# A change to a kernel

A Trainium2 kernel in raw Bass. Each change is traced through the code before it is run; then its result is given, and at the end why.

## The inputs

The reference program's inputs, by name, type and shape:

~~~text
x: float32 [8, 256, 256]
ctx_1024: float32 [8, 120, 256]
L0_attn_Wq: float32 [256, 1024]
L0_attn_Wk: float32 [256, 1024]
L0_attn_Wv: float32 [256, 1024]
L0_attn_Wo: float32 [1024, 256]
L0_attn_bo: float32 [256]
L0_xattn_Wq: float32 [256, 256]
L0_xattn_Wk: float32 [256, 256]
L0_xattn_Wv: float32 [256, 256]
L0_xattn_gru_wih: float32 [768, 256]
L0_xattn_gru_whh: float32 [768, 256]
L0_xattn_gru_bih: float32 [768]
L0_xattn_gru_bhh: float32 [768]
L0_xattn_slot_norm_w: float32 [256]
L0_xattn_input_norm_w: float32 [256]
L0_ffn_gate_w: float32 [256, 8]
L0_ffn_gate_b: float32 [8]
L0_ffn_sh_w1: float32 [256, 1024]
L0_ffn_sh_b1: float32 [1024]
L0_ffn_sh_w2: float32 [1024, 256]
L0_ffn_sh_b2: float32 [256]
L0_ffn_ew1: float32 [8, 256, 1024]
L0_ffn_eb1: float32 [8, 1024]
L0_ffn_ew2: float32 [8, 1024, 256]
L0_ffn_eb2: float32 [8, 256]
~~~

## The kernel

This version passes the check below. Parts that the changes do not touch are left out, as marked.

~~~python
import itertools
from contextlib import ExitStack
import concourse.bass as bass
from concourse import mybir
F32 = mybir.dt.float32
F16 = mybir.dt.float16
BF16 = mybir.dt.bfloat16
U32 = mybir.dt.uint32
I32 = mybir.dt.int32
ALU = mybir.AluOpType
ACT = mybir.ActivationFunctionType
AX = mybir.AxisListType.X
P = 128
WS = 64.0
# ... lines 15 to 20 left out
HILO = ((0, 0), (0, 1), (1, 0))
def split_matmuls(pe, out, pairs, first=True, last=True, **kw):
    products = [(w[i], x[j]) for w, x in pairs for i, j in HILO]
    for n, (w, x) in enumerate(products):
        mm = pe.matmul(out, w, x, start=first and n == 0, stop=last and n == len(products) - 1, **kw)
    return mm
def decoder_layer(nc, a, out):
    PE, SC, VE, PO, SY = nc.tensor, nc.scalar, nc.vector, nc.gpsimd, nc.sync
    NB, S, D = a["x"].shape
    M = a["ctx_1024"].shape[1]
    INNER = a["L0_attn_Wq"].shape[1]
    HD = 64
    E, _, I = a["L0_ffn_ew1"].shape
    T = NB * S
    NT, DC, IC = T // P, D // P, I // P
    PAIRS = INNER // P
    ITEMS = NB * PAIRS
    DOUBLES = PAIRS // 2
    STAGES = NB * DOUBLES
    G3 = 3 * D
    GT = 512
    NG = T // GT
    BG = GT // S
    ITERS = 3
    STEPS = ITERS * NG
    TG = GT // P
    NTILE = 2 * T // P + E - 1
    SCALE = float(HD) ** -0.5
    XSCALE = float(D) ** -0.5
    top = ExitStack()
    with top:
        def sb(ctx, name, shape, dt=F32):
            return ctx.enter_context(nc.sbuf_tensor(name, shape, dt))
        def sem(name):
            return top.enter_context(nc.semaphore(name))
        STAGED = 3
        ps = top.enter_context(nc.psum_tensor("ps", [P, 8, 512], F32))
        ident = sb(top, "ident", [P, P])
        ones = sb(top, "ones", [P, P])
        one_f16 = sb(top, "one_f16", [P, 1], F16)
# ... lines 61 to 66 left out
        xT = sb(top, "xT", [P, NG, 2, DC, GT], F16)
        slots = sb(top, "slots", [P, NG, DC, GT])
        sw = sb(top, "sw", [P, 8 * I], F16)
        xg = sb(top, "xg", [P, 2, D + 2])
        gw = sb(top, "gw", [P, DC, E])
        gwh = [sb(top, f"gw_{i}", [P, DC, E], F16) for i in range(2)]
# ... lines 73 to 84 left out
        def batch_xT(i, b):
            return xT[:, b * S // GT, i, :, b * S % GT:b * S % GT + S]
        def part(t, at, n, dt=F32):
            v = t if t.dtype == dt else t.bitcast(dt)
            size = 2 if dt == F16 else 4
            return v[:, at // size:at // size + n]
        sw_flat = sw[:, :]
        slots_flat = slots[:, :, :, :].rearrange("p g c t -> p (g c t)")
# ... lines 93 to 97 left out
        halves = nc.dram_tensor("halves", [PIECES, P, 2 * I], F16, kind="Internal").ap()
# ... lines 99 to 122 left out
        wn = [part(sw_flat, 6 * I * i, 6 * D).rearrange("p (g n) -> p g n", n=D) for i in range(2)]
        wk, wq = (part(sw_flat, 12 * I + 2 * I * i, DC * D).rearrange("p (c n) -> p c n", c=DC) for i in range(2))
        wv = part(slots_flat, 4 * NB * D, DC * D).rearrange("p (c n) -> p c n", c=DC)
        ctxt = part(slots_flat, 0, NB * D).rearrange("p (b n) -> p b n", b=NB)
        xw_in = sem("xw_in")
        NLOAD = 10
        def context_loads():
# ... lines 130 to 141 left out
            for n, (dst, src) in enumerate(loads):
                SY.dma_start(dst, src, allow_slow_non_contiguous=n >= 6).then_inc(xw_in, 16)
        held = ExitStack()
        whh = [sb(held, f"whh{i}", [P, DC, G3], F16) for i in range(2)]
        kq = [sb(held, f"kq{i}", [P, DC, NB * M], F16) for i in range(2)]
        b_tz = sb(held, "b_tz", [P, 6])
        snw = sb(held, "snw", [P, DC])
        ssc = sb(held, "ssc", [P, NB])
        rc = sb(held, "rc", [P, NB])
        wst = [sb(held, f"wst{i}", [P, DC * INNER]) for i in range(4)]
        wqkv = [sb(held, f"wqkv{i}", [P, DC, 3, INNER], F16) for i in range(2)]
        wihT = part(wst[0], 0, DC * G3).rearrange("p (c n) -> p c n", c=DC)
        sqc = part(wst[1], 0, D)
        wb = part(wst[2], 0, DC * G3).rearrange("p (c n) -> p c n", c=DC)
        wa = part(wst[2], 4 * DC * G3, DC * D).rearrange("p (c n) -> p c n", c=DC)
        pnT = part(wst[3], 0, DC * NB * M).rearrange("p (c n) -> p c n", c=DC)
        wbh = [part(wst[0], 2 * DC * G3 * i, DC * G3, F16).rearrange("p (c n) -> p c n", c=DC) for i in range(2)]
        pnh = [part(wst[1], 2 * DC * NB * M * i, DC * NB * M, F16).rearrange("p (c n) -> p c n", c=DC) for i in range(2)]
        vw = [w[:, :, :, :].rearrange("p c k n -> p (c k n)").rearrange("p (b n) -> p b n", b=NB) for w in wqkv]
# ... lines 161 to 163 left out
        half = NB * M // 2
        TURNS, CONTEXTS, FOLDS, KEYS = 6, 10, 14, 18
        SHARES_MADE = KEYS + 2 * (NG - 1)
        VW_SHARES = 2 * NB
        def prep_tensor(n):
# ... lines 169 to 180 left out
            elif n < CONTEXTS:
                ch, k = (n - TURNS) // 2, (n - TURNS) % 2
                if n == TURNS:
                    PE.wait_ge(c_scaled, NB)
                for at in range(NB // 2):
                    mm = PE.transpose(bank[:, at * M:at * M + M], ctxt[0:M, k * NB // 2 + at, ch * P:ch * P + P],
# ... lines 187 to 210 left out
        def prep_scalar(n, bank):
            SC.wait_ge(xw_mm, n + 1)
            SC.copy(slots[:, (n - KEYS) // 2, (n - KEYS) % 2, :], ps[:, bank, :]).then_inc(h_out, 1)
        def prep_vector(n):
            bank = ps[:, 6, :]
            VE.wait_ge(xw_mm, n + 1)
            if n < TURNS:
# ... lines 218 to 225 left out
                else:
                    VE.tensor_scalar(cols(whh[0]), src, WS, None, ALU.mult).then_inc(xw_hi, 1)
                    VE.wait_ge(xw_hi, s + 1)
                    VE.scalar_tensor_tensor(cols(whh[1]), src, WS, cols(whh[0]), ALU.mult,
                                            ALU.subtract).then_inc(xw_out, 1)
# ... lines 231 to 241 left out
            else:
                d, k = (n - FOLDS) // 2, (n - FOLDS) % 2
                m = slice(k * half, (k + 1) * half)
                VE.tensor_scalar(kq[0][:, d, m], bank[:, 0:half], snw[:, d:d + 1], None, ALU.mult).then_inc(xw_hi, 1)
                VE.wait_ge(xw_hi, 5 + n - FOLDS + 1)
                VE.scalar_tensor_tensor(kq[1][:, d, m], bank[:, 0:half], snw[:, d:d + 1], kq[0][:, d, m], ALU.mult,
                                        ALU.subtract).then_inc(xw_out, 1)
        def context_biases():
# ... lines 250 to 254 left out
            VE.tensor_scalar(snw[:, :], nw[:, 1, :], XSCALE * WS, None, ALU.mult).then_inc(bias_done, 1)
            VE.wait_ge(bias_done, 4)
        def context_squares(b):
            if b == 0:
                SC.wait_ge(xw_in, 16 * NLOAD)
                SC.wait_ge(w_lo, 10)
            else:
                SC.wait_ge(c_sq, b)
            SC.activation(sqc[0:M, :], ctxt[0:M, b, :], ACT.Square, accum_out=ssc[0:M, b:b + 1]).then_inc(c_sq, 1)
        def context_mean():
            VE.wait_ge(c_sq, NB)
            VE.tensor_scalar(ssc[0:M, :], ssc[0:M, :], 1.0 / D, RMS_EPS, ALU.mult, ALU.add).then_inc(c_eps, 1)
        def context_root():
            PO.wait_ge(c_eps, 1)
            PO.tensor_tensor(rc[0:M, :], ssc[0:M, :], powh[0:M, 0:NB], ALU.pow).then_inc(c_made, 1)
        def context_scale(b):
            VE.wait_ge(c_made, 1)
            VE.tensor_scalar(ctxt[0:M, b, :], ctxt[0:M, b, :], rc[0:M, b:b + 1], None, ALU.mult).then_inc(c_scaled, 1)
        FOLDED = [(wb, wbh, r, slice(0, G3), WS) for r in range(DC)] + [
            (pnT, pnh, r, slice(k * half, (k + 1) * half), 1.0) for k in range(2) for r in range(DC)]
        FOLDED_AT = {26: (0,), 27: (1,), 28: (2,), 29: (3, 4), 30: (5,)}
        def folded_high(q):
            src, parts, r, cols, scale = FOLDED[q]
            if q == 0:
                PO.wait_ge(xw_out, FOLDS)
            PO.tensor_scalar(parts[0][:, r, cols], src[:, r, cols], scale, None, ALU.mult).then_inc(c_made, 1)
        def folded_low(q):
            src, parts, r, cols, scale = FOLDED[q]
            VE.wait_ge(c_made, 1 + q + 1)
            VE.scalar_tensor_tensor(parts[1][:, r, cols], src[:, r, cols], scale, parts[0][:, r, cols], ALU.mult,
                                    ALU.subtract).then_inc(xw_out, 1)
        def vw_bank(i):
            return (6, 0, 2, 3, 1, 2, 3, 1, 0)[i] if i <= 2 * 4 else i % 4
        def vw_tensor(i):
            b, k = i // 2, i % 2
            before = [q for q in range(i) if vw_bank(q) == vw_bank(i)]
            if before:
                PE.wait_ge(vw_lo, before[-1] + 1)
            elif i == 0:
# ... lines 294 to 300 stand in the diff
                PE.wait_ge(o_hi, STAGES)
                PE.wait_ge(o_lo, STAGES)
            rows, cols = slice(b * M, (b + 1) * M), slice(k * 3 * P, (k + 1) * 3 * P)
            mm = split_matmuls(PE, ps[0:M, vw_bank(i), 0:3 * P], [
                ([pnh[h][:, r, rows] for h in range(2)], [wbh[h][:, r, cols] for h in range(2)]) for r in range(DC)])
            mm.then_inc(vw_mm, 1)
        def vw_part(i, h):
            return vw[h][0:M, i // 2, i % 2 * 3 * P:(i % 2 + 1) * 3 * P]
        def vw_high(i):
            SC.wait_ge(vw_mm, i + 1)
            SC.copy(vw_part(i, 0), ps[0:M, vw_bank(i), 0:3 * P]).then_inc(vw_hi, 1)
        def vw_low(i):
            VE.wait_ge(vw_hi, i + 1)
            VE.tensor_tensor(vw_part(i, 1), ps[0:M, vw_bank(i), 0:3 * P], vw_part(i, 0), ALU.subtract).then_inc(vw_lo, 1)
        sh = [[part(wst[2 + g], 2 * DC * GT * i, DC * GT, F16).rearrange("p (c n) -> p c n", c=DC) for i in range(2)]
              for g in range(2)]
        sq = part(wst[2], 4 * DC * GT, DC * GT).rearrange("p (c n) -> p c n", c=DC)
        sqs = part(wst[3], 4 * DC * GT, GT)
# ... lines 319 to 332 left out
        def high_part(n):
# ... lines 334 to 339 left out
            SC.copy(sh[n % NG][0][:, :, :], slots[:, n % NG, :, :]).then_inc(h_hi, 1)
# ... lines 341 to 373 left out
        def low_part(n):
# ... lines 375 to 377 left out
            VE.tensor_tensor(sh[n % NG][1][:, :, :], slots[:, n % NG, :, :], sh[n % NG][0][:, :, :],
                             ALU.subtract).then_inc(h_lo, 1)
        def mean_square(n):
            VE.wait_ge(ss_mm, n + 1)
            if n >= 1:
                VE.wait_ge(r_pow, n)
            VE.tensor_scalar(msq[:, :], ps[:, 6, 0:TG], 1.0 / (D if n < WHOLE else D * SQ_UP), RMS_EPS, ALU.mult,
                             ALU.add).then_inc(r_msq, 1)
        def slot_root(n):
            PO.wait_ge(r_msq, meaned(n))
            if n >= 1:
                PO.wait_ge(rb_mm, n)
            PO.tensor_tensor(rms[:, :], msq[:, :], powh[:, 0:TG], ALU.pow).then_inc(r_pow, 1)
        p_out = [sem(f"p_out{u}") for u in range(STAGED)]
        with ExitStack() as c:
# ... lines 393 to 399 stand in the diff
            oT = [sb(c, f"oT{i}", [P, PAIRS, S], F16) for i in range(2)]
            nmx, den, rden = ([sb(c, f"{k}{u}", [P, 4, 2]) for u in range(2)] for k in ("nmx", "den", "rden"))
            bst = sb(c, "bst", [P, 2, 6])
            mv = sb(c, "mv", [P, 2, 2])
            ve = sb(c, "ve", [P, 2])
            rstd = sb(c, "rstd", [P, 2])
            warm = sb(c, "warm", [P, 1])
            piece = [sb(c, f"piece{u}", [P, I]) for u in range(STAGED)]
            parted = [sb(c, f"parted{u}", [P, 2 * I], F16) for u in range(STAGED)]
            bo_in = sem("bo_in")
            p_in = [sem(f"p_in{u}") for u in range(STAGED)]
            p_hi, p_lo = sem("p_hi"), sem("p_lo")
            w_in = [sem(f"w_in{i}") for i in range(4)]
            x_in = [sem(f"x_in{i}") for i in range(3)]
            w_rest, w_hi, w_lo, bo_added = sem("w_rest"), sem("w_hi"), sem("w_lo"), sem("bo_added")
# ... lines 415 to 421 stand in the diff
            nc.all_engine_barrier()
            FIRST, LAST = -2, STAGES
            X_EARLY = 2
            SHARES = PAIRS // 2
            WQ, WK, WV, WO = range(4)
            FIRST_COLS = INNER // 2
            CUTS = ((WQ, 0), (WK, 0), (WV, 0), (WQ, 1), (WK, 1), (WV, 1), (WO, 0), (WO, 1), (WO, 2), (WO, 3))
            HIGH_AT = {-2: (3,), -1: (4, 5), 0: (6,), 1: (7,), 2: (8,), 3: (9,)}
            LOW_AT = {-1: (3, 4), 0: (5, 6), 1: (7,), 2: (8,), 3: (9,)}
            def weight_part(t, n, h):
                if n == WO:
                    return t[:, 2 * h:2 * h + 2, :]
                return t[:, :, h * FIRST_COLS:(h + 1) * FIRST_COLS]
            def query_tile(t):
                return slice(0, P) if t == 0 else slice(P, 3 * P)
            def batch_ending(j):
                return j // DOUBLES - 1 if j >= DOUBLES and j % DOUBLES == 0 else None
            def batch_turned(j):
                return j // DOUBLES + X_EARLY if j % DOUBLES == 1 and j // DOUBLES + X_EARLY < NB else None
# ... lines 441 to 452 left out
            for j in range(LOW_FROM, STAGES):
                for place, n in enumerate(room(j)):
# ... lines 455 to 476 left out
            def piece_high(q):
# ... lines 478 to 480 left out
                SC.mul(piece_part(q, 0), like_part(q), WS).then_inc(p_hi, 1)
            def piece_low(n):
# ... lines 483 to 489 left out
                VE.scalar_tensor_tensor(share(piece_part(q, 1)), share(like_part(q)), WS, share(piece_part(q, 0)), ALU.mult,
                                        ALU.subtract).then_inc(p_lo, 1)
# ... lines 492 to 533 left out
            def attention_pool():
                def normalise(m, p):
                    u = m % 2
                    PO.wait_ge(recip, 2 * m + p + 1)
                    for h in (2 * p, 2 * p + 1):
                        for t in range(2):
                            r = query_tile(t)
# ... lines 541 to 544 left out
                    PO.wait_ge(bo_in, 16)
                    rows = xs[:, 2 * b:2 * b + 2, :]
                    PO.tensor_tensor(rows, rows, bo[:, :].unsqueeze(1).broadcast_to((P, 2, D)),
                                     ALU.add).then_inc(bo_added, 1)
                def root(b):
                    PO.wait_ge(y_stat, 5 * (b + 1))
                    PO.tensor_tensor(rstd[:, :], ve[:, :], powh[:, 0:2], ALU.pow).then_inc(y_rstd, 1)
                for j in range(FIRST, LAST + 1):
                    if j >= 0 and j % DOUBLES == 0 and j // DOUBLES < NB:
                        add_bias(j // DOUBLES)
                    if 0 <= j + 1 < STAGES:
                        normalise(j + 1, 0)
# ... lines 557 to 563 stand in the diff
                square_sums(0)
                root(NB - 1)
                slot_root(0)
                PO.wait_ge(zeroed, 32)
            def attention_tensor():
                def turn_inputs(b):
                    PE.wait_ge(x_in[min(b, 2)], 16)
                    bank = input_bank(b)
                    shares = (b - X_EARLY) * DOUBLES + 1 - SHARES_FROM + 1
                    if shares > 0:
                        PE.wait_ge(xw_out, shares)
                    for ch in range(DC):
                        for t in range(S // P):
                            tr = PE.transpose(ps[:, bank, ch * S + t * P:ch * S + t * P + P],
                                              xs[:, 2 * b + t, ch * P:ch * P + P], ident[:, :])
                    tr.then_inc(x_turned, 1)
                def turn_prob(m):
                    for p in range(2):
                        if m + 1 < STAGES:
                            PE.wait_ge(masked, 8 * (m + 1) + 4 * (p + 1))
                        PE.wait_ge(normed, 8 * m + 4 * (p + 1))
                        for h in (2 * p, 2 * p + 1):
                            for blk in range(3):
                                mm = PE.transpose(ps[:, 2 + h, blk * P:blk * P + P],
                                                  prob[m % 2][:, h, blk * P:blk * P + P], ident[:, :])
                        mm.then_inc(p_turned, 1)
# ... lines 590 to 596 stand in the diff
                    for k in range(2):
                        if n == 0:
                            PE.wait_ge(w_lo, k + 1)
                        if n == PAIRS // 2:
                            PE.wait_ge(w_lo, k + 4)
                        w = [[wqkv[h][:, ch, k, cols] for h in range(2)] for ch in range(DC)]
                        x = [[batch_xT(h, b)[:, ch, :] for h in range(2)] for ch in range(DC)]
                        mm = split_matmuls(PE, ps[:, 0, k * S:(k + 1) * S], list(zip(w, x)))
                    mm.then_inc(qk_mm, 1)
                def scores(m):
# ... lines 607 to 618 stand in the diff
                    PE.wait_ge(v_out, min(m + 2, STAGES))
                    for p in range(2):
                        for t, key, at in ((0, 0, 0), (1, 0, P), (1, 1, 2 * P)):
                            for h in range(2):
                                r = slice(HD * h, HD * h + HD)
                                mm = PE.matmul(ps[r, 1, (2 * p + t) * P:(2 * p + t) * P + P], v_sb[m % 2][:, key, p, r],
                                               pT[:, 2 * p + h, at:at + P], start=key == 0, stop=key == t,
                                               skip_group_check=True)
                    mm.then_inc(o_mm, 1)
                def project_v(m):
                    b, at = m // DOUBLES, m % DOUBLES * 2 * P
# ... lines 630 to 634 left out
                    elif m == 1:
                        PE.wait_ge(v_out, 1)
                    if m == DOUBLES // 2:
                        PE.wait_ge(w_lo, 6)
                    for t in range(S // P):
# ... lines 640 to 663 left out
                for j in range(FIRST, LAST + 1):
                    if 0 <= j + 1 < STAGES:
                        scores(j + 1)
                    if 0 <= j - 1 < STAGES:
                        if j == LAST:
# ... lines 669 to 671 left out
                    if j + 2 < STAGES:
                        project_qk(2 * (j + 2))
                    if share_at(j) is not None:
                        turned = min(X_EARLY + (j + 2) // DOUBLES, NB)
# ... lines 676 to 678 left out
                    if j == LAST:
                        vw_tensor(2)
                        vw_tensor(3)
                    if 0 <= j < STAGES:
                        turn_prob(j)
                    if 0 <= j - 1 < STAGES:
                        output_projection(j - 1)
                    if j + 2 < STAGES:
                        project_qk(2 * (j + 2) + 1)
                    if batch_turned(j) is not None:
# ... lines 689 to 691 left out
                    if 0 <= j + 1 < STAGES:
# ... lines 693 to 696 left out
            def attention_scalar():
                def inputs_high(b):
                    SC.wait_ge(x_turned, b + 1)
                    bank = input_bank(b)
                    SC.copy(batch_xT(0, b),
                            ps[:, bank, :].rearrange("p (c t) -> p c t", c=DC)).then_inc(x_hi, 1)
                def weight_high(i):
# ... lines 704 to 709 left out
                    src = wst[n][:, :].rearrange("p (c n) -> p c n", c=DC if n < 3 else PAIRS)
                    SC.mul(weight_part(hi, n, h), weight_part(src, n, h), WS).then_inc(w_hi, 1)
                def exponentials(m, p):
                    u = m % 2
                    for h in (2 * p, 2 * p + 1):
                        SC.wait_ge(masked, 8 * m + 2 * (h + 1))
                        for t in range(2):
                            at = prob[u][:, h, query_tile(t)]
                            SC.activation(at, at, ACT.Exp, bias=nmx[u][:, h, t:t + 1], scale=-1.0,
                                          accum_out=den[u][:, h, t:t + 1]).then_inc(exped, 1)
                def queries_keys(n):
# ... lines 721 to 732 stand in the diff
                        SC.wait_ge(o_mm, m - 1)
                    SC.mul(v_sb[m % 2][:, :, :, :], ps[:, 1, :].rearrange("p (t m n) -> p t m n", t=2, m=2),
                           1 / WS).then_inc(v_out, 1)
                def heads_high(m):
                    slot, b = 2 * (m % DOUBLES), m // DOUBLES
                    SC.wait_ge(o_mm, m + 1)
                    if b >= 1:
                        SC.wait_ge(y_mm, (b - 1) * SHARES + slot // 2 + 1)
                    SC.copy(oT[0][:, slot:slot + 2, :].rearrange("p s q -> p (s q)"), ps[:, 1, :]).then_inc(o_hi, 1)
                inputs_high(0)
                weight_high(0)
                weight_high(1)
                inputs_high(1)
                weight_high(2)
                for j in range(FIRST, LAST + 1):
                    if 0 <= j < STAGES:
                        values_out(j)
                    if 0 <= j + 1 < STAGES:
                        exponentials(j + 1, 0)
                    if j == LAST:
                        vw_high(0)
# ... lines 754 to 777 stand in the diff
                    if batch_turned(j) is not None:
                        inputs_high(batch_turned(j))
                squared_slots(0)
                high_part(1)
                vw_high(2)
                vw_high(3)
                squared_slots(1)
                vw_high(4)
            def attention_vector():
                def inputs_low(b):
                    VE.wait_ge(x_hi, b + 1)
                    bank = input_bank(b)
                    VE.tensor_tensor(batch_xT(1, b),
                                     ps[:, bank, :].rearrange("p (c t) -> p c t", c=DC),
                                     batch_xT(0, b), ALU.subtract).then_inc(x_lo, 1)
                def weight_low(i):
                    n, h = CUTS[i]
                    VE.wait_ge(w_hi, i + 1)
                    hi, lo = ((w[:, :, n, :] for w in wqkv) if n < 3 else (w[:, :, :] for w in wo))
                    src = wst[n][:, :].rearrange("p (c n) -> p c n", c=DC if n < 3 else PAIRS)
                    VE.scalar_tensor_tensor(weight_part(lo, n, h), weight_part(src, n, h), WS, weight_part(hi, n, h),
                                            ALU.mult, ALU.subtract).then_inc(w_lo, 1)
                def masks(m, p):
                    u = m % 2
                    VE.wait_ge(s_mm, 2 * m + p + 1)
                    if p == 0 and m >= 2:
                        VE.wait_ge(p_turned, 2 * (m - 1))
                    for h in (2 * p, 2 * p + 1):
                        for t in range(2):
# ... lines 807 to 812 stand in the diff
                    VE.reciprocal(rden[u][:, h, :], den[u][:, h, :]).then_inc(recip, 1)
                def probs_turned(m):
# ... lines 815 to 821 stand in the diff
                    VE.wait_ge(o_hi, m + 1)
                    VE.tensor_tensor(lo, ps[:, 1, :], hi, ALU.subtract).then_inc(o_lo, 1)
                def add_projection(b):
                    rows = xs[:, 2 * b:2 * b + 2, :]
                    VE.wait_ge(bo_added, b + 1)
                    VE.wait_ge(y_mm, SHARES * (b + 1))
                    VE.scalar_tensor_tensor(rows, ps[:, 7, :].rearrange("p (t n) -> p t n", n=D), 1 / WS, rows, ALU.mult,
                                            ALU.add).then_inc(y_added, 1)
                    VE.wait_ge(y_added, b + 1)
                    for t in range(2):
                        VE.bn_stats(bst[:, t, :], xs[:, 2 * b + t, :]).then_inc(y_stat, 1)
                    VE.wait_ge(y_stat, 5 * b + 2)
                    if b >= 1:
                        VE.wait_ge(y_out, 2 * b)
                    for t in range(2):
                        VE.bn_aggr(mv[:, t, :], bst[:, t, :]).then_inc(y_stat, 1)
                    VE.wait_ge(y_stat, 5 * b + 4)
                    VE.tensor_scalar(ve[:, :].unsqueeze(2), mv[:, :, 1:2], LN_EPS, None,
                                     ALU.add).then_inc(y_stat, 1)
                def first_norm(b):
                    VE.wait_ge(y_rstd, b + 1)
                    for t in range(2):
                        row = xs[:, 2 * b + t, :]
                        VE.tensor_scalar(row, row, mv[:, t, 0:1], rstd[:, t:t + 1], ALU.subtract,
# ... lines 846 to 851 left out
                VE.wait_ge(const_cut, 3)
                for j in range(FIRST, LAST + 1):
                    if 0 <= j + 1 < STAGES:
                        masks(j + 1, 0)
                        masks(j + 1, 1)
                    if j == LAST:
                        vw_low(0)
                        vw_low(1)
                    for n in low_shares.get((j, 0), ()):
                        piece_low(n)
                    if 0 <= j + 1 < STAGES:
# ... lines 863 to 868 stand in the diff
                        reciprocals(j + 1, 1)
                    if batch_ending(j - 1) is not None and j - 1 < LAST:
                        first_norm(batch_ending(j - 1))
                    share = share_at(j)
                    if share is not None and share < KEYS:
# ... lines 874 to 896 stand in the diff
                vw_low(3)
                mean_square(0)
                first_norm(NB - 1)
            attention_sync()
            attention_loads()
            constants_pool()
            attention_scalar()
            constants_vector()
            attention_vector()
            attention_tensor()
            attention_pool()
# ... lines 908 to 952 left out
        def norm_scale(g):
            VE.wait_ge(n_rstd, g + 1)
            for t in range(TG):
                row = xs[:, g * TG + t, :]
                VE.tensor_scalar(row, row, mv2[g % 2][:, t, 0:1], rs2[g % 2][:, t:t + 1], ALU.subtract,
# ... lines 958 to 965 left out
        def norm_high(g):
            SC.wait_ge(n_forth, g + 1)
            SC.copy(xT[:, g, 0, :, :], ps[:, norm_pair(g):norm_pair(g) + 2, :]).then_inc(n_hi, 1)
        def norm_low(g):
            VE.wait_ge(n_hi, g + 1)
            VE.tensor_tensor(xT[:, g, 1, :, :], ps[:, norm_pair(g):norm_pair(g) + 2, :], xT[:, g, 0, :, :],
                             ALU.subtract).then_inc(n_lo, 1)
        def gate_cuts():
            VE.wait_ge(gate_in, 32)
            VE.tensor_scalar(gwh[0][:, :, :], gw[:, :, :], WS, None, ALU.mult).then_inc(gate_cut, 1)
            VE.wait_ge(gate_cut, 1)
            VE.scalar_tensor_tensor(gwh[1][:, :, :], gw[:, :, :], WS, gwh[0][:, :, :], ALU.mult,
                                    ALU.subtract).then_inc(gate_cut, 1)
# ... lines 979 to 987 left out
        def norm_logits(g):
            VE.wait_ge(gate_mm, g + 1)
            VE.scalar_tensor_tensor(lg[:, g * TG:(g + 1) * TG, :],
                                    ps[:, norm_pair(g), 0:TG * E].rearrange("p (t e) -> p t e", e=E), 1 / WS,
# ... lines 992 to 1017 left out
        with ExitStack() as c:
            sh.extend([sb(c, f"s{i}{g}", [P, DC, GT], F16) for i in range(2)] for g in range(2, NG))
            sqh = [sb(c, f"sqs{i}", [P, GT], F16) for i in range(2)]
            rr = sb(c, "rr", [P, GT])
            sc = sb(c, "sc", [P, BG, S])
            ex = sb(c, "ex", [P, BG, S])
            an = sb(c, "an", [P, GT])
            anh = [[sb(c, f"an{i}{u}", [P, GT], F16) for i in range(2)] for u in range(2)]
# ... lines 1026 to 1032 left out
            tr_, tz, hn, t1, t2, nn, dl = (sb(c, k, [P, GT]) for k in ("tr_", "tz", "hn", "t1", "t2", "nn", "dl"))
# ... lines 1034 to 1046 left out
            def slots_tensor():
# ... lines 1048 to 1052 left out
                def context_scores(n):
# ... lines 1054 to 1058 left out
                    for k in range(BG):
                        m = slice((g * BG + k) * M, (g * BG + k + 1) * M)
                        w = [[kq[h][:, ch, m] for h in range(2)] for ch in range(DC)]
                        x = [[sh[g][h][:, ch, k * S:(k + 1) * S] for h in range(2)] for ch in range(DC)]
                        mm = split_matmuls(PE, ps[0:M, 5, k * S:(k + 1) * S], list(zip(w, x)))
                    mm.then_inc(sc_mm, 1)
                def column_sums(n):
# ... lines 1066 to 1070 left out
                    for t in range(TG):
                        k = t * P // S
# ... lines 1073 to 1085 left out
                def from_update(n, bank, chunk, alone):
                    g, u = n % NG, n % 2
                    for k in range(BG):
                        w = [vw[i][0:M, g * BG + k, chunk * P:chunk * P + P] for i in range(2)]
                        x = [anh[u][i][0:M, k * S:(k + 1) * S] for i in range(2)]
                        mm = split_matmuls(PE, ps[:, bank, k * S:(k + 1) * S], [(w, x)], first=alone and k == 0,
# ... lines 1092 to 1173 left out
            def slots_scalar():
                def sums_high(n):
# ... lines 1176 to 1178 left out
                    SC.mul(sqh[0][:, :], sqs[:, :], SQ_UP).then_inc(h_sq, 1)
                def rms_out(n):
# ... lines 1181 to 1183 left out
                    SC.copy(rr[0:M, :], ps[0:M, 4, :]).then_inc(rr_out, 1)
# ... lines 1185 to 1191 left out
                def weights(n):
# ... lines 1193 to 1195 left out
                    SC.copy(anh[n % 2][0][0:M, :], an[0:M, :]).then_inc(an_hi, 1)
                def gate_r(n, ch):
# ... lines 1198 to 1201 left out
                    SC.activation(tr_[:, :], ps[:, 0, :], ACT.Tanh, bias=b_tz[:, ch:ch + 1],
                                  scale=0.5 / WS).then_inc(tr_out, 1)
                def gate_z(n, ch):
# ... lines 1205 to 1208 left out
                    SC.activation(tz[:, :], ps[:, 1, :], ACT.Tanh, bias=b_tz[:, DC + ch:DC + ch + 1],
                                  scale=0.5 / WS).then_inc(tz_out, 1)
                def hidden_n(n, ch):
# ... lines 1212 to 1215 left out
                    SC.activation(hn[:, :], ps[:, 2, :], ACT.Identity, bias=bhh[:, 2 * DC + ch:2 * DC + ch + 1],
                                  scale=0.5 / WS).then_inc(hn_out, 1)
# ... lines 1218 to 1276 left out
            def difference(n, ch):
# ... lines 1278 to 1281 left out
                PO.tensor_tensor(dl[:, :], slots[:, n % NG, ch, :], nn[:, :], ALU.subtract).then_inc(dl_out, 1)
            def slots_pool():
                def weights_low(n):
                    PO.wait_ge(an_hi, n + 1)
                    PO.tensor_tensor(anh[n % 2][1][0:M, :], an[0:M, :], anh[n % 2][0][0:M, :],
                                     ALU.subtract).then_inc(an_lo, 1)
# ... lines 1288 to 1309 left out
            def slots_vector():
                def sums_low(n):
# ... lines 1312 to 1314 left out
                    VE.scalar_tensor_tensor(sqh[1][:, :], sqs[:, :], SQ_UP, sqh[0][:, :], ALU.mult,
                                            ALU.subtract).then_inc(r_msq, 1)
                def scaled_scores(n):
# ... lines 1318 to 1321 left out
                    for k in range(BG):
                        VE.tensor_tensor_reduce(sc[0:M, k, :], ps[0:M, 5, k * S:(k + 1) * S],
                                                rr[0:M, k * S:(k + 1) * S], 1 / WS, LOWEST, ALU.mult, ALU.max,
# ... lines 1325 to 1339 left out
                def weights(n):
# ... lines 1341 to 1345 left out
                    for k in range(BG):
                        cols = slice(k * S, (k + 1) * S)
# ... lines 1348 to 1354 left out
                def candidate(n, ch):
# ... lines 1356 to 1360 left out
                    VE.scalar_tensor_tensor(t2[:, :], ps[:, 3, :], 1 / WS, t1[:, :], ALU.mult,
# ... lines 1362 to 1437 left out
        with ExitStack() as c:
            e1 = sb(c, "e1", [P, E, DC, 2, I], F16)
            e2 = sb(c, "e2", [P, E, IC, 2, D], F16)
            s1c = [part(sw_flat, 4 * I * i, DC * I, F16).rearrange("p (c n) -> p c n", c=DC) for i in range(2)]
            s2c = [part(sw_flat, 8 * I + 4 * I * i, DC * I, F16).rearrange("p (c n) -> p c n", c=IC) for i in range(2)]
            hf = [part(slots_flat, 2 * I * k, GT) for k in range(2)]
            hh = [[part(slots_flat, 4 * I + I * (2 * k + i), GT, F16) for i in range(2)] for k in range(3)]
# ... lines 1445 to 1450 left out
            he = [[part(xT_flat, 2 * I * (2 * u + i), I, F16).rearrange("p (k t) -> p k t", k=IC) for i in range(2)]
                  for u in range(2)]
            zf = part(slots_flat, 10 * I, I)
            xgT = [[part(slots_flat, 14 * I + 2 * D * (2 * u + i), D, F16).rearrange("p (c t) -> p c t", c=DC)
# ... lines 1455 to 1476 left out
            numbers = route(NT).bitcast(F16).rearrange("p (k t) -> p k t", k=2)
            tile_up, tile_of, pos_in = (route(2, NT) for _ in range(3))
            ramps = reused[:, 0:P + 2 * NT + 1].bitcast(I32)
            meant = part(reused, 0, HALF * NTILE, F16).rearrange("p (t n) -> p t n", n=NTILE)
            cmp2 = reused[:, 0:NTILE * E].rearrange("p (t e) -> p t e", e=E)
            at_pos = [part(slots_flat, 12 * I + 2 * I * u, HALF * P, F16).rearrange("p (t n) -> p t n", n=P) for u in range(2)]
            at_tile = [part(slots_flat, 10 * I + I * u, HALF * NTILE, F16).rearrange("p (t n) -> p t n", n=NTILE)
# ... lines 1484 to 1513 left out
            def store_tokens(g):
                SY.wait_ge(n_norm, TG * (g + 1))
                SY.dma_start(rows_x[P + g * GT:P + (g + 1) * GT, 0:D].rearrange("(t p) d -> p t d", p=P),
                             xs[:, g * TG:(g + 1) * TG, :]).then_inc(x_stored, 16)
            BASES = (0, 1, NG - 1, 2)
            def store_base(g):
                SY.wait_ge(O_sum, BASES.index(g) + 1)
                SY.dma_start(back_y[P + g * GT:P + (g + 1) * GT, :].rearrange("(t p) d -> p t d", p=P),
# ... lines 1522 to 1565 left out
            def ffn_pool():
                def hidden_low(m):
# ... lines 1568 to 1570 left out
                    PO.tensor_tensor(hh[m % 3][1], hf[m % 2], hh[m % 3][0], ALU.subtract).then_inc(H_low, 1)
# ... lines 1572 to 1586 left out
            def experts_from(engine, i):
                _, values = nc.values_load_multi_w_load_instructions(
                    tile_e[0:1, i:min(i + LOADED, NTILE)], engines=(engine,), min_val=0, max_val=E - 1,
                    skip_runtime_bounds_check_because="a count of at least zero, cut at E - 1 where it is made",
# ... lines 1591 to 1650 left out
            def ffn_tensor():
# ... lines 1652 to 1674 left out
                for m in range(MF + 2):
# ... lines 1676 to 1679 left out
                    for work in beside.get(m, ()):
# ... lines 1681 to 1690 left out
            def hidden(m):
# ... lines 1692 to 1694 left out
                SC.activation(hf[m % 2], ps[:, late_bank(m), :], ACT.Gelu_apprx_tanh, bias=b1s[:, m % IC:m % IC + 1],
                              scale=1 / WS).then_inc(H_gelu, 1)
# ... lines 1697 to 1699 left out
                SC.copy(hh[m % 3][0], hf[m % 2]).then_inc(H_hi, 1)
# ... lines 1701 to 1723 left out
            def choose_experts():
# ... lines 1725 to 1729 left out
                VE.tensor_tensor(lg, lg, bc(s1), ALU.subtract).then_inc(r_line, 1)
# ... lines 1731 to 1741 left out
                VE.tensor_tensor(w1, d2, bc(m2), ALU.subtract).then_inc(r_line, 1)
# ... lines 1743 to 1768 left out
            def place_rows():
# ... lines 1770 to 1780 left out
                VE.tensor_tensor(first, ends, tiles, ALU.subtract).then_inc(r_line, 1)
# ... lines 1782 to 1797 left out
                VE.tensor_scalar(tile_of, tile_up, ROUND, None, ALU.subtract).then_inc(r_line, 1)
# ... lines 1799 to 1801 left out
            def part_choices(n):
                k, t = n // 2, slice(n % 2 * HALF, (n % 2 + 1) * HALF)
# ... lines 1804 to 1838 left out
            def shared_out(g):
                VE.wait_ge(b_in, 48)
                VE.wait_ge(O_mm, (g + 1) * IC)
                VE.scalar_tensor_tensor(
                    shared[g], ps[:, down_bank(g):down_bank(g) + 2, :].rearrange("p b (t d) -> p (b t) d", d=D),
                    1 / WS, b2s[:, :].unsqueeze(1).broadcast_to((P, TG, D)), ALU.mult, ALU.add).then_inc(O_out, 1)
# ... lines 1845 to 1896 left out
            def experts_pool():
# ... lines 1898 to 1907 left out
                PO.tensor_scalar(ident_up, ident[:, :], WS, None, ALU.mult).then_inc(made, 1)
# ... lines 1909 to 1918 left out
            ident_up = part(routes, 0, P)
            st3 = part(routes, 4 * P, 6 * NT).rearrange("p (t n) -> p t n", n=6)
            mv3 = part(routes, 4 * (P + 6 * NT), 2 * NT).rearrange("p (t n) -> p t n", n=2)
            ve3, rs3, sh3, mn3 = (part(routes, 4 * (P + (8 + k) * NT), NT) for k in range(4))
            def experts_tensor():
                def up_chunk(i, e, k):
# ... lines 1925 to 1927 left out
                    for n, (ch, (h, j)) in enumerate(itertools.product(range(DC), HILO)):
# ... lines 1929 to 1936 left out
                def tile_pair(up, e_up, down, e_down):
                    if up is not None:
                        PE.wait_ge(g_lo, up + 1)
                        PE.wait_ge(g_hi, up + 1)
                    if down is not None:
# ... lines 1942 to 1951 left out
                    for k in range(IC):
                        if up is not None and up >= 2 and k % 4 == 0:
                            PE.wait_ge(U_bias, 2 * (up - 2) + k // 4 + 1)
                        ups = up_chunk(up, e_up, k) if up is not None else iter(())
                        downs = down_chunk(down, e_down, k) if down is not None else iter(())
# ... lines 1957 to 1961 left out
                        if up is not None and k % 4 == 3:
                            last_up.then_inc(U_mm, 1)
                    if down is not None:
# ... lines 1965 to 2002 left out
            def experts_scalar():
                def turned(i):
# ... lines 2005 to 2007 left out
                    SC.copy(xgT[i % 2][0], ps[:, 7, 0:D].rearrange("p (c t) -> p c t", c=DC)).then_inc(g_hi, 1)
                def front(i):
                    for q in range(2):
                        z = zf[:, q * GT:(q + 1) * GT]
# ... lines 2012 to 2018 left out
                    SC.copy(he[i % 2][0], zf.rearrange("p (k t) -> p k t", k=IC)).then_inc(U_hi, 1)
# ... lines 2020 to 2040 left out
            def experts_vector():
                def turned(i):
# ... lines 2043 to 2045 left out
                    VE.tensor_tensor(xgT[i % 2][1], ps[:, 7, 0:D].rearrange("p (c t) -> p c t", c=DC), xgT[i % 2][0],
                                     ALU.subtract).then_inc(g_lo, 1)
                    u, col = i % 2, slice(i, i + 1)
# ... lines 2049 to 2052 left out
                def biased(i, e):
                    u = i % 2
                    for q in range(2):
                        z = zf[:, q * GT:(q + 1) * GT].rearrange("p (k t) -> p k t", k=4)
# ... lines 2057 to 2060 left out
                        VE.scalar_tensor_tensor(z, ps[:, 2 * u + q, :].rearrange("p (k t) -> p k t", k=4), 1 / WS,
                                                bias, ALU.mult, ALU.add).then_inc(U_bias, 1)
                def hidden_low(i):
                    VE.wait_ge(U_hi, i + 1)
                    VE.tensor_tensor(he[i % 2][1], zf.rearrange("p (k t) -> p k t", k=IC), he[i % 2][0],
                                     ALU.subtract).then_inc(U_lo, 1)
                def back(i, e):
# ... lines 2068 to 2074 left out
                    VE.scalar_tensor_tensor(yo[u][:, :], ps[:, 4 + u, D:2 * D], 1 / WS, b2e[:, bass.ds(e, 1), :].squeeze(1),
                                            ALU.mult, ALU.add).then_inc(D_out, 1)
                    VE.wait_ge(D_out, 2 * i + 1)
                    VE.scalar_tensor_tensor(yo[u][:, :], ps[:, 4 + u, 0:D], 1 / WS, yo[u][:, :], ALU.mult,
# ... lines 2079 to 2102 left out
            def late_low(m):
                VE.wait_ge(H_hi, m + 1)
                VE.wait_ge(O_mm, m - 2)
                VE.tensor_tensor(hh[m % 3][1], hf[m % 2], hh[m % 3][0], ALU.subtract).then_inc(H_late, 1)
# ... lines 2107 to 2127 left out
            def combine_vector():
# ... lines 2129 to 2142 left out
                for n in range(TG // CT):
# ... lines 2144 to 2148 left out
                    VE.tensor_scalar(ve3[:, first:first + CT], mv3[:, first:first + CT, 1], LN_EPS * WS * WS, None,
                                     ALU.add).then_inc(f_stat, 1)
                for n in range(TG // CT):
                    VE.wait_ge(f_rstd, FOUR_ROOTED * FOURS + n + 1)
                    for t in range(EARLY + CT * n, EARLY + CT * n + CT):
                        VE.tensor_scalar(xs[:, t, :], sums(t), mv3[:, t, 0:1], rs3[:, t:t + 1], ALU.subtract,
                                         ALU.mult).then_inc(f_late, 1)
            def combine_pool():
                for q in range(FOURS):
                    u = slice(TG * q, TG * q + TG)
# ... lines 2159 to 2165 left out
                for n in range(TG // CT):
                    u = slice(EARLY + CT * n, EARLY + CT * n + CT)
# ... lines 2168 to 2204 left out
~~~

## The check

Each version is built for the chip and then run in the instruction-level simulator with its race detector on. The run must end, and the outputs must be finite and agree with the reference within bounds. A version can fail by a data race, a semaphore race, a deadlock, NaN or inf, wrong values, a read of memory that it has not written, or a refusal by the build. The simulator fills memory that was never written with NaN and refuses most reads of bytes that still belong to an earlier tile.

## Change 1, to the kernel above

~~~diff
--- before.py
+++ after.py
@@ -294,7 +294,7 @@
                 PE.wait_ge(h_out, SHARES_MADE - KEYS)
                 PE.wait_ge(xw_out, KEYS + len(FOLDED))
             elif i == 1:
-                PE.wait_ge(qk_out, ITEMS)
+                PE.wait_ge(qk_lo, ITEMS)
             elif i < 4:
                 PE.wait_ge(pT_out, 2 * STAGES)
             else:
@@ -393,7 +393,8 @@
             wo = [sb(c, f"wo{i}", [P, PAIRS, D], F16) for i in range(2)]
             bo = sb(c, "bo", [P, D])
             zrow = sb(c, "zrow", [P, D + 2])
-            qk = [part(slots_flat, 4 * 3 * DC * GT + 8 * S * i, 2 * S).rearrange("p (k t) -> p k t", k=2) for i in range(2)]
+            qk = [[part(slots_flat, 4 * 3 * DC * GT + 8 * S * u + 4 * S * i, 2 * S, F16).rearrange("p (k t) -> p k t", k=2)
+                   for i in range(2)] for u in range(2)]
             v_sb = [sb(c, f"v{i}", [P, S // P, 2, P]) for i in range(2)]
             prob = [sb(c, f"prob{i}", [P, 4, 384]) for i in range(2)]
             pT = sb(c, "pT", [P, 4, 384])
@@ -415,7 +416,7 @@
             x_turned, x_hi, x_lo = sem("x_turned"), sem("x_hi"), sem("x_lo")
             qk_mm, v_mm, s_mm, p_turned, o_mm, y_mm = (
                 sem(k) for k in ("qk_mm", "v_mm", "s_mm", "p_turned", "o_mm", "y_mm"))
-            qk_out, v_out, masked, exped = (sem(k) for k in ("qk_out", "v_out", "masked", "exped"))
+            qk_hi, qk_lo, v_out, masked, exped = (sem(k) for k in ("qk_hi", "qk_lo", "v_out", "masked", "exped"))
             recip, normed, pT_out, o_hi, o_lo = (
                 sem(k) for k in ("recip", "normed", "pT_out", "o_hi", "o_lo"))
             y_added, y_stat, y_rstd, y_out = (sem(k) for k in ("y_added", "y_stat", "y_rstd", "y_out"))
@@ -557,7 +558,7 @@
                         normalise(j + 1, 1)
                     if batch_ending(j) is not None and j < LAST:
                         root(batch_ending(j))
-                    if j == 8:
+                    if j == SHARES + NB:
                         context_root()
                     for q in FOLDED_AT.get(j, ()):
                         folded_high(q)
@@ -590,7 +591,7 @@
                 def project_qk(n):
                     b, cols = n // PAIRS, slice(n % PAIRS * P, n % PAIRS * P + P)
                     if n >= 1:
-                        PE.wait_ge(qk_out, n)
+                        PE.wait_ge(qk_lo, n)
                     if n % PAIRS == 0:
                         PE.wait_ge(x_hi, b + 1)
                         PE.wait_ge(x_lo, b + 1)
@@ -607,12 +608,13 @@
                     if m >= 2:
                         PE.wait_ge(pT_out, 2 * (m - 1))
                     for p in range(2):
-                        PE.wait_ge(qk_out, 2 * m + p + 1)
+                        PE.wait_ge(qk_lo, 2 * m + p + 1)
                         for t in range(2):
-                            for h in range(2):
-                                r = slice(HD * h, HD * h + HD)
-                                mm = PE.matmul(ps[:, 2 + 2 * p + h, query_tile(t)], qk[p][r, 0, t * P:t * P + P],
-                                               qk[p][r, 1, 0:(t + 1) * P], start=True, stop=True)
+                            for n, (i, j) in enumerate(HILO):
+                                for h in range(2):
+                                    r = slice(HD * h, HD * h + HD)
+                                    mm = PE.matmul(ps[:, 2 + 2 * p + h, query_tile(t)], qk[p][i][r, 0, t * P:t * P + P],
+                                                   qk[p][j][r, 1, 0:(t + 1) * P], start=n == 0, stop=n == len(HILO) - 1)
                         mm.then_inc(s_mm, 1)
                 def weigh_values(m):
                     PE.wait_ge(pT_out, 2 * (m + 1))
@@ -721,12 +723,12 @@
                     SC.wait_ge(qk_mm, n + 1)
                     if n >= 2:
                         SC.wait_ge(s_mm, n - 1)
-                    SC.mul(qk[n % 2][:, :, :], ps[:, 0, :].rearrange("p (k t) -> p k t", k=2), 1 / WS).then_inc(qk_out, 1)
+                    SC.mul(qk[n % 2][0][:, :, :], ps[:, 0, :].rearrange("p (k t) -> p k t", k=2), 1 / WS).then_inc(qk_hi, 1)
                 def probs_turned(m):
                     SC.wait_ge(p_turned, 2 * m + 2)
                     if m >= 1:
                         SC.wait_ge(o_mm, m)
-                    SC.copy(pT[:, 2:4, :], ps[:, 4:6, 0:384]).then_inc(pT_out, 1)
+                    SC.copy(pT[:, 1:4, :], ps[:, 3:6, 0:384]).then_inc(pT_out, 1)
                 def values_out(m):
                     SC.wait_ge(v_mm, m + 1)
                     if m >= 2:
@@ -754,24 +756,23 @@
                         vw_high(1)
                     if 0 <= j - 1 < STAGES:
                         heads_high(j - 1)
-                    if j <= 0:
+                    if j + 2 < STAGES:
                         queries_keys(2 * (j + 2))
                     if 0 <= j + 1 < STAGES:
                         exponentials(j + 1, 1)
-                    if 0 < j < STAGES - 2:
-                        queries_keys(2 * (j + 2))
                     if 0 <= j < STAGES:
                         probs_turned(j)
                     for q in high_at.get(j, ()):
                         piece_high(q)
-                    if SHARES <= j < 2 * SHARES:
-                        context_squares(2 * (j - SHARES))
-                        context_squares(2 * (j - SHARES) + 1)
+                    if SHARES <= j < SHARES + NB:
+                        context_squares(j - SHARES)
                     if share_at(j) is not None and share_at(j) >= KEYS:
                         prep_scalar(share_at(j), 6)
+                    if j < 0:
+                        queries_keys(2 * (j + 2) + 1)
                     for i in HIGH_AT.get(j, ()):
                         weight_high(i)
-                    if j + 2 < STAGES:
+                    if 0 <= j < STAGES - 2:
                         queries_keys(2 * (j + 2) + 1)
                     if j == LAST - 1:
                         high_part(0)
@@ -807,6 +808,10 @@
                             r = query_tile(t)
                             VE.tensor_tensor_reduce(prob[u][:, h, r], ps[:, 2 + h, r], mask[:, r], -SCALE, HIGHEST,
                                                     ALU.add, ALU.min, nmx[u][:, h, t:t + 1]).then_inc(masked, 1)
+                def queries_keys(n):
+                    VE.wait_ge(qk_hi, n + 1)
+                    VE.scalar_tensor_tensor(qk[n % 2][1][:, :, :], ps[:, 0, :].rearrange("p (k t) -> p k t", k=2), 1 / WS,
+                                            qk[n % 2][0][:, :, :], ALU.mult, ALU.subtract).then_inc(qk_lo, 1)
                 def reciprocals(m, p):
                     u, h = m % 2, slice(2 * p, 2 * p + 2)
                     VE.wait_ge(exped, 8 * m + 4 * (p + 1))
@@ -815,7 +820,7 @@
                     VE.wait_ge(p_turned, 2 * m + 1)
                     if m >= 1:
                         VE.wait_ge(o_mm, m)
-                    VE.tensor_copy(pT[:, 0:2, :], ps[:, 2:4, 0:384]).then_inc(pT_out, 1)
+                    VE.tensor_copy(pT[:, 0, :], ps[:, 2, 0:384]).then_inc(pT_out, 1)
                 def heads_low(m):
                     slot = 2 * (m % DOUBLES)
                     hi, lo = (oT[i][:, slot:slot + 2, :].rearrange("p s q -> p (s q)") for i in range(2))
@@ -863,6 +868,8 @@
                         reciprocals(j + 1, 0)
                     if 0 <= j - 1 < STAGES:
                         heads_low(j - 1)
+                    if j + 2 < STAGES:
+                        queries_keys(2 * (j + 2))
                     if 0 <= j < STAGES:
                         probs_turned(j)
                     if 0 <= j + 1 < STAGES:
@@ -874,23 +881,26 @@
                         prep_vector(share)
                     for q in FOLDED_AT.get(j - 1, ()):
                         folded_low(q)
+                    if j < 0:
+                        queries_keys(2 * (j + 2) + 1)
                     for i in LOW_AT.get(j, ()):
                         weight_low(i)
                     for n in low_shares.get((j, 1), ()):
                         piece_low(n)
+                    if batch_ending(j) is not None and j < LAST:
+                        add_projection(batch_ending(j))
+                    if 0 <= j < STAGES - 2:
+                        queries_keys(2 * (j + 2) + 1)
                     for n in low_shares.get((j, 2), ()):
                         piece_low(n)
                     if j == 5:
                         context_biases()
-                    if j == 8:
+                    if j == SHARES + NB:
                         context_mean()
-                    if 9 <= j < 9 + NB // 2:
-                        context_scale(2 * (j - 9))
-                        context_scale(2 * (j - 9) + 1)
+                    if SHARES + NB < j <= SHARES + 2 * NB:
+                        context_scale(j - SHARES - NB - 1)
                     if batch_turned(j) is not None:
                         inputs_low(batch_turned(j))
-                    if batch_ending(j) is not None and j < LAST:
-                        add_projection(batch_ending(j))
                 low_part(0)
                 add_projection(NB - 1)
                 vw_low(2)
~~~

### Trace

1. The hunks in order.
   - `vw_tensor(1)` waits on `qk_lo` for ITEMS instead of `qk_out`.
   - `qk` becomes four F16 views in `slots_flat`.
   - `qk_out` splits into `qk_hi` and `qk_lo`.
   - Pool's `context_root` moves from j == 8 to j == SHARES + NB.
   - `project_qk` waits on `qk_lo`.
   - `scores` waits on `qk_lo` and issues three products per block, into banks 2..5.
   - Scalar's `queries_keys` writes the high half. Scalar `probs_turned` takes heads 1..3 (banks 3..5).
   - Scalar's loop moves `queries_keys` and runs one `context_squares` per j, for j in SHARES..SHARES+NB-1.
   - Vector gains `queries_keys` (low half, bank 0), and its `probs_turned` takes head 0 (bank 2).
   - Vector's loop gains the two calls and moves `add_projection`. `context_mean` goes to SHARES + NB, and `context_scale` runs once per j, for SHARES+NB < j <= SHARES+2*NB.

2. Constants. `weight_part` for WO takes `2 * h:2 * h + 2` with h up to 3, so PAIRS = 8, DOUBLES = 4 and SHARES = 4. The removed squares loop covered b = 0..2*SHARES-1 = 0..7, and `context_mean` waits `c_sq` >= NB, so NB = 8. Then STAGES = 32, LAST = 32 and ITEMS = 64. An input bank of 512 holds DC*S, and ctxt turns use D = DC*128; S = 256 and DC = 2 fit.

3. Views of `qk`. 2*S F16 elements are 1024 bytes = 4*S. The offsets 8*S*u + 4*S*i give 0, 1024, 2048 and 3072, which are disjoint. The old pair of 8*S bytes each ended at 16*S as well, so no neighbour is newly touched.

4. Is `qk[..][0]` overwritten too early? Scalar waits `s_mm` >= n-1, which is the scores of item n-2. Those scores waited for `qk_lo` >= n-1, so Vector's read of the old high half is finished too. Vector's write to `qk[..][1]` follows `qk_hi` >= n+1, which carries the same `s_mm` wait. Ordered.

5. Bank 0: PE writes item n after `qk_lo` >= n. Scalar reads after `qk_mm`, and Vector reads after `qk_hi`. The two readers never overlap, and PE returns only after the later one.

6. Scores accumulation. For each (p, t), heads 0 and 1 start at partitions 0 and 64, which are different row tiles, but they write banks 2+2p and 3+2p. The Trainium skill's PSUM page says a first matmul clears the bits of the whole bank on the quadrants that it writes, here all four. Does t = 1 destroy t = 0? The t = 0 group has finished its three products before t = 1 opens, and only bits are cleared. Interleaving h touches another bank, so both groups hold. Operands are F16 on both sides, and the HILO order is right.

7. `probs_turned`. Vector waits `p_turned` >= 2m+1 and reads bank 2, while PE may be writing banks 4 and 5 for p = 1. Scalar waits 2m+2 before banks 3..5. The writes to pT are head 0 and heads 1..3, disjoint. `pT_out` still rises by two per stage.

8. First trips. At j = -2 Scalar makes high 0, Vector makes low 0, and PE's item 1 waits `qk_lo` >= 1. High 1 and low 1 come before `weight_high(3)` and `weight_low(3)`, and item 1 needs only the early cuts. Item 4 at j = 0 waits `w_lo` 4 and 5, supplied by `weight_low(3)` and `weight_low(4)` at j = -1. No cycle here.

9. Context chain timing. Squares run at j = 4..11, and b = 0 needs `w_lo` >= 10, given by `weight_low(9)` at j = 3. Mean and root come at j = 12. Vector issues `context_scale(0)` at j = 13 and `context_scale(7)` at j = 20. Previously scaling covered j = 9..12. Who reads `ctxt`? `prep_tensor` does: `if n == TURNS: PE.wait_ge(c_scaled, NB)`, so share 6 needs all eight scalings.

10. At which j is share 6? The body of `share_at` and the value of SHARES_FROM are left out, but printed lines bound them. `turn_inputs` counts shares as `(b - X_EARLY) * DOUBLES + 1 - SHARES_FROM + 1`, with the turn at j = (b-2)*4+1. That is one share and one `xw_out` per j, consecutively.
    - Pool's `folded_high(0)` at j = 26 waits `xw_out` >= FOLDS = 14, so share 13 must be done.
    - Suppose share 13 were at j = 28. Vector's `prep_vector` there follows `probs_turned(28)`. That needs `normed` from `normalise(28, ..)`, which Pool issues at j = 27, behind its wait. The original would hang, yet it passes.
    - Share 13 is therefore at j <= 27, and share 6 at j <= 20.
    If all 24 shares fit before LAST, share 6 falls near j = 14.

11. Does even j = 20 suffice? In Vector's loop `prep_vector(share)` stands above the context block. At share 6 it executes `VE.wait_ge(xw_mm, n + 1)` = 7. PE's share 6 first waits `c_scaled` >= 8. The last increment comes from `context_scale(7)` at Vector j = 20, after the `prep_vector` of any j <= 20. Vector waits for PE and PE waits for an instruction behind Vector's wait: a cycle. With share 6 at j = 14, only batch 0 has been scaled (j = 13), so `c_scaled` stands at 1 of 8. In the old loop all eight were issued by j = 12, so the cycle is new.

12. Could another engine supply `c_scaled`? The printed increment is only in Vector's `context_scale`, and the diff changes no share placement or SHARES_FROM. The engine queues run in order, so neither side passes the other.

13. `add_projection` now precedes the odd `queries_keys`. PE's `output_projection(j-1)` stands before `project_qk(2*(j+2)+1)`, so its `y_mm` does not depend on that low half. No cycle arises there.

14. Weighing. The attention split holds in banks, bytes and semaphores. The retimed context preparation does not: PE at share TURNS waits for eight scalings, while Vector waits for that share before issuing them. It relies on the share positions bounded in step 10, and no schedule escapes it. The forecast is that the run stops in a deadlock around j = 14, before any output is complete.

Verdict before the run: it deadlocks (chance of passing: 7 in 100).

### Result

The version deadlocked.

~~~text
DeadlockException: Deadlock detected!
simulate(): machine quiescent with 25 timeline(s) still parked — deadlock:
  core 0 I-146: parked on SemWait { wait: SyncWait { sync_type: semaphore, id: 133, ant_name: Some("p_lo"), wait_mode: sem_ge_imm, wait_value: Some(64), wait_reg: None }, receive_overhead_ns: 0 }
  core 0 I-1853: parked on SemWait { wait: SyncWait { sync_type: semaphore, id: 151, ant_name: Some("p_turned"), wait_mode: sem_ge_imm, wait_value: Some(29), wait_reg: None }, receive_overhead_ns: 11 }
  core 0 I-4278: parked on SemWait { wait: SyncWait { sync_type: semaphore, id: 112, ant_name: Some("c_scaled"), wait_mode: sem_ge_imm, wait_value: Some(8), wait_reg: None }, receive_overhead_ns: 29 }
  core 0 I-6521: parked on SemWait { wait: SyncWait { sync_type: semaphore, id: 159, ant_name: Some("recip"), wait_mode: sem_ge_imm, wait_value: Some(32), wait_reg: None }, receive_overhead_ns: 35 }
[cut]
~~~

## Trying a fix

Step 11 found this cycle: `c_scaled` >= 8 is PE's wait at share 6, and `p_turned` >= 29 is Vector's `probs_turned(14)`, behind PE's `turn_prob(14)`. The repair must issue all eight scalings by Vector j = 13; the spread squares and the mean can stay.

~~~diff
--- before.py
+++ after.py
@@ -898,6 +898,7 @@
                     if j == SHARES + NB:
                         context_mean()
-                    if SHARES + NB < j <= SHARES + 2 * NB:
-                        context_scale(j - SHARES - NB - 1)
+                    if j == SHARES + NB + 1:
+                        for b in range(NB):
+                            context_scale(b)
                     if batch_turned(j) is not None:
                         inputs_low(batch_turned(j))
~~~

Vector at j = 13 needs only PE's work through j = 13 and Pool's root from j = 12, so `c_scaled` reaches 8 without PE's share 6. The increments and their total stay eight. The remaining risk lies after j = 14, which the failed run never reached: the F16 halves' accuracy, the key shares, and the folds near j = 26 to 31. The printed waits there look ordered, so a pass is likely. Chance of passing: 85 in 100.

The patched version passed the check.

The run confirms that the cycle is gone and nothing behind it fails in the simulator (not run on a chip). The patch cures it and keeps the spread squares, but bunches the scalings in one trip.

"must issue all eight scalings by Vector j = 13" is too strict: j = 14 ahead of `probs_turned(14)` would do. "needs only PE's work" and Pool's root omits Scalar's `exped` and `qk_hi`. "Step 11 found this cycle" holds for PE's wait alone: for Vector, step 11 named the wait on `xw_mm`, not the one on `p_turned`.

## Why change 1 failed

A wait must not need an increment that sits behind its own dependant in another queue. The rule comes from the code: PE's share stands before `turn_prob(j)`, and Vector's later scalings stand behind `probs_turned(j)`. The old loop was protected because it issued every scaling at j = 9..12. The Trainium skill's page on hangs names unsatisfiable waits as a cause, so a chip would hang too (not run).

The trace in hindsight. The forecast was right. Steps 9 to 11 decided it.

Step 11 misplaces Vector's stop: its "Vector waits for PE" through `xw_mm` 7 is a wait that Vector never reaches. Vector parks earlier in the same trip, in `probs_turned(14)`, because PE's share precedes `turn_prob(14)`.

Step 10 rested on left-out share placement and bounded it at j <= 20. The message settles j = 14. The attention split of steps 3 to 7 also stands in the patched version.

To carry over. When work is spread over more loop trips, recount the trip at which its last increment is issued, and compare it with the trip where another engine waits for the full count and with what that engine still owes the first.
